# Expert weights of the tile loop fetched from DRAM per tile into a ring of eight buffers, in place of a resident SBUF copy selected by the Vector engine

A Trainium2 kernel in raw Bass, reviewed for correctness before it was run.

## The reference

~~~python
import numpy as np
import jax
import jax.numpy as jnp
def _softmax(x, axis=-1):
    return jax.nn.softmax(x, axis=axis)
def _gelu(x):
    return jax.nn.gelu(x, approximate=True)
def _silu(x):
    return jax.nn.silu(x)
def _sigmoid(x):
    return jax.nn.sigmoid(x)
def _layernorm(x, axis=-1, eps=1e-05):
    m = jnp.mean(x, axis=axis, keepdims=True)
    v = jnp.var(x, axis=axis, keepdims=True)
    return (x - m) / jnp.sqrt(v + eps)
def _scatter_add(tgt, idx, src, axis=0):
    return tgt.at[idx].add(src)
def _segment_sum(src, seg, n):
    return jax.ops.segment_sum(src, seg, n)
kernel_name = 'mk_metaformer_d1_conv_nchw512_r4_29a44b'
def setup_inputs(seed: int=0):
    np.random.seed(seed)
    _w = jnp.asarray
    def _rec_inputs():
        import jax
        import jax.numpy as jnp
        _gk = jax.random.key(seed)
        x = -0.0003482 + 1 * jax.random.normal(jax.random.fold_in(_gk, 1), (4, 128, 24, 24), jnp.float32)
        return x
    x = _rec_inputs()
    def _L0_conv_setup():
        import jax, jax.numpy as jnp
        import numpy as np
        HEADS = 8
        DIM = 128
        SCALE = (DIM // HEADS) ** (-0.5)
        key = jax.random.key(seed)
        k1, k2, k3, k4 = jax.random.split(key, 4)
        B, C, H, W = (4, DIM, 24, 24)
        x = jax.random.normal(k1, (B, C, H, W), dtype=jnp.float32)
        w_qkv = jax.random.normal(k2, (3 * DIM, DIM), dtype=jnp.float32) * DIM ** (-0.5)
        w_out = jax.random.normal(k3, (DIM, DIM), dtype=jnp.float32) * DIM ** (-0.5)
        b_out = jax.random.normal(k4, (DIM,), dtype=jnp.float32) * 0.01
        return {'x': x, 'w_qkv': w_qkv, 'w_out': w_out, 'b_out': b_out}
    _L0_conv_all = _L0_conv_setup()
    _L0_conv_in = {k: v for k, v in _L0_conv_all.items() if k in ('w_qkv', 'w_out', 'b_out')}
    del _L0_conv_all
    def _L0_ffn_setup():
        import jax, jax.numpy as jnp
        import numpy as np
        K = 2
        key = jax.random.key(seed)
        k1, k2, k3, k4 = jax.random.split(key, 4)
        B, L, D, H, E = (8, 256, 128, 256, 16)
        x = jax.random.normal(k1, (B, L, D), dtype=jnp.float32)
        W_gate = jax.random.normal(k2, (D, E), dtype=jnp.float32) * 0.02
        W1 = jax.random.normal(k3, (E, D, H), dtype=jnp.float32) * 0.02
        W2 = jax.random.normal(k4, (E, H, D), dtype=jnp.float32) * 0.02
        return {'x': x, 'W_gate': W_gate, 'W1': W1, 'W2': W2}
    _L0_ffn_all = _L0_ffn_setup()
    _L0_ffn_in = {k: v for k, v in _L0_ffn_all.items() if k in ('W_gate', 'W1', 'W2')}
    del _L0_ffn_all
    return {'x': x, 'L0_conv_w_qkv': _L0_conv_in['w_qkv'], 'L0_conv_w_out': _L0_conv_in['w_out'], 'L0_conv_b_out': _L0_conv_in['b_out'], 'L0_ffn_W_gate': _L0_ffn_in['W_gate'], 'L0_ffn_W1': _L0_ffn_in['W1'], 'L0_ffn_W2': _L0_ffn_in['W2']}
def reference(x, L0_conv_w_qkv, L0_conv_w_out, L0_conv_b_out, L0_ffn_W_gate, L0_ffn_W1, L0_ffn_W2):
    import jax
    import jax.numpy as jnp
    def _L0_conv_ref(x, w_qkv, w_out, b_out):
        import jax, jax.numpy as jnp
        import numpy as np
        HEADS = 8
        DIM = 128
        SCALE = (DIM // HEADS) ** (-0.5)
        b, c, h, w = x.shape
        heads = HEADS
        d = c // heads
        qkv = jnp.einsum('bchw,oc->bohw', x, w_qkv)
        qkv = qkv.reshape(b, 3, heads, d, h, w)
        qkv = jnp.transpose(qkv, (1, 0, 2, 4, 5, 3))
        q, k, v = (qkv[0], qkv[1], qkv[2])
        dots = jnp.einsum('bhxid,bhxjd->bhxij', q, k) * SCALE
        attn = jax.nn.softmax(dots, axis=-1)
        out = jnp.einsum('bhxij,bhxjd->bhxid', attn, v)
        out = jnp.transpose(out, (0, 1, 4, 2, 3)).reshape(b, heads * d, h, w)
        out = jnp.einsum('bchw,oc->bohw', out, w_out) + b_out[None, :, None, None]
        return out
    def _L0_ffn_ref(x, W_gate, W1, W2):
        import jax, jax.numpy as jnp
        import numpy as np
        K = 2
        B, L, D = x.shape
        E = W_gate.shape[1]
        xf = x.reshape(-1, D)
        T = xf.shape[0]
        probs = jax.nn.softmax(xf @ W_gate, axis=-1)
        top_g, top_i = jax.lax.top_k(probs, K)
        gates = jnp.zeros((T, E), dtype=x.dtype).at[jnp.arange(T)[:, None], top_i].set(top_g)
        def step(y, params):
            W1e, W2e, ge = params
            h = jax.nn.gelu(xf @ W1e, approximate=False)
            return (y + ge[:, None] * (h @ W2e), None)
        y0 = jnp.zeros((T, D), dtype=x.dtype)
        y, _ = jax.lax.scan(step, y0, (W1, W2, gates.T))
        return y.reshape(B, L, D)
    def _gn(v, G=32, eps=1e-05):
        B_, C_, H_, W_ = v.shape
        g = v.reshape(B_, G, C_ // G, H_, W_)
        m = jnp.mean(g, axis=(2, 3, 4), keepdims=True)
        s = jnp.var(g, axis=(2, 3, 4), keepdims=True)
        return ((g - m) / jnp.sqrt(s + eps)).reshape(v.shape)
    def _ln_c(v, eps=1e-06):
        m = jnp.mean(v, axis=1, keepdims=True)
        s = jnp.var(v, axis=1, keepdims=True)
        return (v - m) / jnp.sqrt(s + eps)
    def _ln_t(v, eps=1e-05):
        m = jnp.mean(v, axis=-1, keepdims=True)
        s = jnp.var(v, axis=-1, keepdims=True)
        return (v - m) / jnp.sqrt(s + eps)
    def _to_tokens(v):
        B_, C_, H_, W_ = v.shape
        return v.reshape(B_, C_, H_ * W_).transpose(0, 2, 1)
    def _from_tokens(t, like):
        B_, C_, H_, W_ = like.shape
        return t.transpose(0, 2, 1).reshape(B_, C_, H_, W_)
    x = x + _L0_conv_ref(_ln_c(x), L0_conv_w_qkv, L0_conv_w_out, L0_conv_b_out)
    t = _to_tokens(x)
    t = t + _L0_ffn_ref(_ln_t(t), L0_ffn_W_gate, L0_ffn_W1, L0_ffn_W2)
    x = _from_tokens(t, x)
    return x
_drawn_inputs = setup_inputs
def setup_inputs(seed=0):
    import zlib
    import numpy as np
    out = dict(_drawn_inputs(seed))
    spreads = {}
    factors = {'L0_conv_b_out': 5.786, 'L0_ffn_W_gate': 8.0, 'L0_ffn_W1': 8.0, 'L0_ffn_W2': 8.0}
    for name, (base, spread) in spreads.items():
        noise = np.random.default_rng([zlib.crc32(name.encode()), seed]).standard_normal(out[name].shape)
        drawn = base * np.exp(spread * noise) if base else spread * noise
        out[name] = jnp.asarray(drawn.astype(out[name].dtype))
    for name, factor in factors.items():
        out[name] = (out[name] * factor).astype(out[name].dtype)
    return out
~~~

## The kernel before

This version passed the check below.

Parts that the change does not touch are left out, as marked.

~~~python
from contextlib import ExitStack
import numpy as np
import concourse.bass as bass
from concourse import mybir
F32 = mybir.dt.float32
BF16 = mybir.dt.bfloat16
I32 = mybir.dt.int32
U32 = mybir.dt.uint32
ALU = mybir.AluOpType
ACT = mybir.ActivationFunctionType
AX = mybir.AxisListType
P = 128
B, C, H, W = 4, 128, 24, 24
HEADS = 8
HD = C // HEADS
SCALE = HD ** -0.5
E = 16
HID = 256
NHALF = HID // P
EPS_C = 1e-6
EPS_T = 1e-5
TOK = B * H * W
TOPK = 2
RG = 4
WP = 32
GT = RG * W
HF = 2
HQ = HEADS // HF
NP = HEADS // 2
GROUPS = [4, 4, 4, 4, 4, 4]
NCH = len(GROUPS)
FIRST = [sum(GROUPS[:k]) for k in range(NCH)]
NGX = max(GROUPS)
CTX = NGX * GT
NBLK = TOK // P
DONE = [0] + [(FIRST[k] + GROUPS[k]) * GT // P for k in range(NCH)]
NBX = max(DONE[k + 1] - DONE[k] for k in range(NCH))
TS = 128
CAP = 2560
IDC, E0C, G0C, DGC, NMC, RSC = (C + i for i in range(6))
RW = C + 6
RA = E + RW
NT = (TOPK * TOK + E * (TS - 1)) // TS
XB = 8
WB = 4
HEAD = NT % XB
LOOPS = NT // XB - 1
E2 = 2 * E
YROWS = TOPK * TOK
WARM = 6
IN_RANGE = "clamped where the tile table is worked out"
SKIP = 8192
WCOLS = HID + NHALF * C
TLC = E + C
def build(nc, x, w_qkvT, w_out, w_outT, b_out, w_gate, w12, out):
    x_v = x.rearrange("b c h w -> c b (h w)")
    out_v = out.rearrange("b c h w -> c b (h w)")
    slots = nc.dram_tensor("slots", (E * CAP, RW), F32, kind="Internal").ap()
    y_rows = nc.dram_tensor("y_rows", (YROWS, C), F32, kind="Internal").ap()
    ctx = ExitStack()
    with ctx:
        def sb(name, shape, dt=F32):
            return ctx.enter_context(nc.sbuf_tensor(name, shape, dt))
        def sem(name):
            return ctx.enter_context(nc.semaphore(name))
        x_sb = sb("x_sb", [P, TOK])
        xb_sb = sb("xb_sb", [P, TOK])
        o_all = sb("o_all", [P, TOK])
        wT = sb("wT", [P, 3, C])
        wout_sb = sb("wout_sb", [P, C])
        bo = sb("bo", [P, 1])
        wg = sb("wg", [P, E])
        w_sb = sb("w_sb", [P, E, WCOLS])
        id_rows = sb("id_rows", [P, TLC])
        wgc, ident = id_rows[:, 0:E], id_rows[:, E:]
        pj_rows = sb("pj_rows", [P, TLC])
        cmat = sb("cmat", [P, P])
        avg = sb("avg", [P, P])
        tri = sb("tri", [P, P], BF16)
        ones = sb("ones", [P, P], BF16)
        hmask = sb("hmask", [P, HEADS])
        kmask = sb("kmask", [P, HQ])
        hscale = sb("hscale", [P, HF, HQ])
        pmask = sb("pmask", [P, 2])
        iota_e = sb("iota_e", [P, E], U32)
        ebase = sb("ebase", [1, E])
        ebase_b = sb("ebase_b", [1, E], BF16)
        zero_c = sb("zero_c", [P, 1])
        eps_c = sb("eps_c", [P, 1])
        eps_t = sb("eps_t", [P, 1])
        lnv = sb("lnv", [P, CTX])
        lnv2 = sb("lnv2", [P, NBX])
        zeros = sb("zeros", [P, 512], BF16)
        pad_rows = sb("pad_rows", [P, RW])
        sq = [sb(f"sq{i}", [P, CTX]) for i in range(2)]
        rstd = sb("rstd", [P, CTX])
        xn = [sb(f"xn{i}", [P, NGX * RG * WP]) for i in range(2)]
        qs = [sb(f"qs{i}", [P, NGX * RG * WP]) for i in range(2)]
        km = [sb(f"km{i}", [P, HQ, CTX]) for i in range(2)]
        vs = [sb(f"vs{i}", [P, NGX * C]) for i in range(2)]
        NSX = HF * NGX * HQ
        mx = sb("mx", [P, NSX])
        den = sb("den", [P, NSX])
        rden = sb("rden", [P, NSX])
        es = [sb(f"es{i}", [P, NSX * W]) for i in range(2)]
        ex = [sb(f"ex{i}", [P, NSX, WP]) for i in range(2)]
        exT = [sb(f"exT{i}", [P, NSX, WP]) for i in range(2)]
# ... lines 108 to 143 left out
        vals = sb("vals", [P, 3])
        offs_i = sb("offs_i", [P, 2, NT], I32)
        rowoff, woff = offs_i[:, 0, :], offs_i[:, 1, :]
        skip = sb("skip", [P, NT])
        ecol = sb("ecol", [P, NT])
        we = [sb(f"we{i}", [P, WCOLS]) for i in range(WB)]
        xs = [sb(f"xs{i}", [P, RW]) for i in range(XB)]
        xq = [sb(f"xq{i}", [P, TS]) for i in range(2)]
# ... lines 152 to 157 left out
        FB = 4
        YB = [(m, min(m + FB, NBLK)) for m in range(0, NBLK, FB)]
        yk = sb("yk", [P, NBLK, TOPK * C])
        ysum = sb("ysum", [P, NBLK, C])
        tT = o_all
        fin = x_sb
        ps = ctx.enter_context(nc.psum_tensor("ps", [P, 8 * 512], F32))
        def bank(i, n=512, p=P):
            return ps[0:p, i * 512:i * 512 + n]
        XC_Q, VAR_K, S0, POS_B, AV0, V_B, TR_B = 0, 1, 2, 3, 4, 4, 6
        CNT = ps[0:P, 5 * 512:5 * 512 + E2]
        TAB = ps[0:P, 5 * 512 + 128:5 * 512 + 128 + 3 * NT]
        def ct(k):
            return GROUPS[k] * GT
        def cols(k):
            return slice(FIRST[k] * GT, (FIRST[k] + GROUPS[k]) * GT)
        def blocks(k):
            return range(DONE[k], DONE[k + 1])
        def nblk(k):
            return DONE[k + 1] - DONE[k]
        def s_view(k):
            return ps[:, S0 * 512:(S0 + 2) * 512].rearrange("p (f n) -> p f n", f=HF)[:, :, 0:GROUPS[k] * HQ * W] \
                .rearrange("p f (a j) -> p f a j", j=W)
        def pos_view(k):
            return bank(POS_B, nblk(k) * E)
        def av_view(k):
            return ps[:, AV0 * 512:(AV0 + 4) * 512].rearrange("p (r n) -> p r n", r=RG)[:, :, 0:2 * GROUPS[k] * W] \
                .rearrange("p r (a n) -> p r a n", a=2)
        s_cst = sem("s_cst")
        s_cstv = sem("s_cstv")
        s_carrier = sem("s_carrier")
        s_masks = sem("s_masks")
        s_xin = [sem(f"s_xin{i}") for i in range(3)]
        s_wqkv = sem("s_wqkv")
        s_wout = sem("s_wout")
        s_wg = sem("s_wg")
        s_bo = sem("s_bo")
        s_wl = sem("s_wl")
        s_pre = sem("s_pre")
        s_wgc = sem("s_wgc")
        s_wtp = sem("s_wtp")
        s_wt = sem("s_wt")
        s_v = sem("s_v")
        s_xc = sem("s_xc")
        s_sq = sem("s_sq")
        s_var = sem("s_var")
        s_xn = sem("s_xn")
        s_qp = sem("s_qp")
        s_kp = sem("s_kp")
        s_q = sem("s_q")
        s_km = sem("s_km")
        s_vp = sem("s_vp")
        s_vs = sem("s_vs")
        s_s = sem("s_s")
        s_sub = sem("s_sub")
        s_e = sem("s_e")
        s_et = sem("s_et")
        s_av = sem("s_av")
        s_av0 = sem("s_av0")
        s_o = sem("s_o")
        s_xb = sem("s_xb")
        s_lg = sem("s_lg")
        s_tl = sem("s_tl")
        s_m0 = sem("s_m0")
        s_oh = sem("s_oh")
        s_gx = sem("s_gx")
        s_pos = sem("s_pos")
        s_pr = sem("s_pr")
        s_macc = sem("s_macc")
        s_meta = sem("s_meta")
        s_scat = [sem(f"s_scat{i}") for i in range(2)]
        s_cnt = sem("s_cnt")
        s_facts = sem("s_facts")
        s_tabp = sem("s_tabp")
        s_tab = sem("s_tab")
        s_ld = [sem(f"s_ld{i}") for i in range(XB)]
        s_xq = sem("s_xq")
        s_trx = sem("s_trx")
        s_xT = sem("s_xT")
        s_h = sem("s_h")
        s_g = sem("s_g")
        s_is1 = sem("s_is1")
        s_ret = sem("s_ret")
        s_we = sem("s_we")
        s_yp = sem("s_yp")
        s_y = sem("s_y")
        s_ysc = [sem(f"s_ysc{i}") for i in range(XB)]
        s_yk = [sem(f"s_yk{i}") for i in range(len(YB))]
        s_ys0 = sem("s_ys0")
        s_ys = sem("s_ys")
        s_yt = sem("s_yt")
        s_fin = sem("s_fin")
        s_out = sem("s_out")
        s_rs, s_mx, s_den, s_rden, s_nrm, s_bst, s_bmv, s_rs2, s_m8, s_i8, s_dm, s_rg, s_lnv, s_lnv2, s_mt, s_df = [
            sem(f"s_{k}") for k in (
                "rs", "mx", "den", "rden", "nrm", "bst", "bmv", "rs2", "m8", "i8", "dm", "rg", "lnv", "lnv2", "mt", "df")]
        NCST = 13
        def has(k):
            return 0 <= k < NCH
        XCUT = [0, 576, 1152, TOK]
        def xpiece(k):
            return next(i for i in range(3) if cols(k).stop <= XCUT[i + 1])
        def tiles(eng, step, last=NT):
            for j in range(HEAD):
                step(0, j)
            with eng.Fori(0, LOOPS) as i:
                for j in range(HEAD, HEAD + XB):
                    step(i, j)
            for t in range(HEAD + LOOPS * XB, last):
                step(0, t)
        def used(i, j):
            return i * 16 + 16 * (j // XB + 1)
        block = ctx.enter_context(nc.Block())
        @block.sync
        def _(sp):
            sp.dma_start(x_sb[:, 0:576], x_v[:, 0, :]).then_inc(s_xin[0], 16)
            sp.dma_start(wT[:, :, :], w_qkvT.rearrange("c (a o) -> c a o", a=3)).then_inc(s_wqkv, 16)
            sp.dma_start(x_sb[:, 576:1152], x_v[:, 1, :]).then_inc(s_xin[1], 16)
            sp.dma_start(x_sb[:, 1152:].rearrange("c (b n) -> c b n", b=2), x_v[:, 2:, :]).then_inc(s_xin[2], 16)
            sp.wait_ge(s_cstv, 2)
            sp.wait_ge(s_xin[2], 16)
            sp.dma_start(slots.rearrange("(e p) w -> p e w", e=E)[0:TS, :, :],
                         pad_rows[:, :].unsqueeze(1).broadcast_to([P, E, RW])).then_inc(s_pre, 16)
            sp.dma_start(w_sb[:, :, :], w12.rearrange("e d n -> d e n")).then_inc(s_wl, 16)
            early = -(-(TOPK * DONE[NCH - 1] * P - E * (TS - 1)) // TS)
            sp.wait_ge(s_tab, 1)
            sp.wait_ge(s_scat[0], 16 * TOPK * DONE[NCH - 1])
            def load(off, i, j):
                sp.dma_start(xs[j % XB][:, :], slots[bass.DynSlice(off, TS), :]).then_inc(s_ld[j % XB], 16)
            def offsets(t, n):
                return nc.values_load_multi_w_load_instructions(
                    rowoff[0:1, bass.ds(t, n)], engines=(sp.engine,), min_val=0, max_val=E * CAP - TS,
                    skip_runtime_bounds_check_because=IN_RANGE)[1]
            for j0 in range(0, XB, 4):
                for j, off in enumerate(offsets(j0, 4)):
                    load(off, 0, j0 + j)
            def reload(i, j, off):
                t = i * XB + j
                if j + XB == early:
                    sp.wait_ge(s_scat[1], 16 * TOPK * (NBLK - DONE[NCH - 1]))
                sp.wait_ge(s_xq, t + 1)
                sp.wait_ge(s_ret, t + 1)
                load(off, i, j)
            for j, off in enumerate(offsets(XB, HEAD)):
                reload(0, j, off)
            with sp.Fori(0, LOOPS) as i:
                for j, off in enumerate(offsets(i * XB + HEAD + XB, XB)):
                    reload(i, HEAD + j, off)
            for b in range(XB):
                sp.wait_ge(s_ysc[b], 16 * len(range(b, NT, XB)))
            y_v = y_rows.rearrange("(n p k) d -> p n (k d)", k=TOPK, p=P)
            for b, (n0, n1) in enumerate(YB):
                sp.dma_start(yk[:, n0:n1, :], y_v[:, n0:n1, :]).then_inc(s_yk[b], 16)
            for b in range(B):
                sp.wait_ge(s_fin, -(-(b + 1) * (TOK // B) // (FB * P)))
                sp.dma_start(out_v[:, b, :], fin[:, b * (TOK // B):(b + 1) * (TOK // B)]).then_inc(s_out, 16)
            sp.wait_ge(s_out, 16 * B)
        @block.gpsimd
        def _(pool):
            g = nc.gpsimd
            g.memset(ident, 0.0).then_inc(s_cst, 1)
            g.memset(tri[:, :], 0.0).then_inc(s_cst, 1)
            g.memset(hmask[:, :], 1.0).then_inc(s_cst, 1)
            pool.wait_ge(s_cst, 3)
            g.affine_select(out=ident, in_=ident, compare_op=ALU.not_equal, fill=1.0,
                            base=0, pattern=[[-1, P]], channel_multiplier=1).then_inc(s_cst, 1)
            g.affine_select(out=tri[:, :], in_=tri[:, :], compare_op=ALU.is_ge, fill=1.0,
                            base=0, pattern=[[-1, P]], channel_multiplier=1).then_inc(s_cst, 1)
            g.affine_select(out=hmask[:, :], in_=hmask[:, :], compare_op=ALU.is_ge, fill=0.0,
                            base=0, pattern=[[-HD, HEADS]], channel_multiplier=1).then_inc(s_cst, 1)
            pool.wait_ge(s_cst, 6)
            g.affine_select(out=hmask[:, :], in_=hmask[:, :], compare_op=ALU.is_ge, fill=0.0,
                            base=HD - 1, pattern=[[HD, HEADS]], channel_multiplier=-1).then_inc(s_cst, 1)
            exact = dict(allow_small_or_imprecise_dtypes=True)
            g.iota(iota_e[:, :], pattern=[[1, E]], base=0, channel_multiplier=0).then_inc(s_cst, 1)
            g.iota(ebase[:, :], pattern=[[CAP, E]], base=0, channel_multiplier=0, **exact).then_inc(s_cst, 1)
            g.iota(iota_s[:, :], pattern=[[0, 1]], base=0, channel_multiplier=TS, **exact).then_inc(s_cst, 1)
            g.iota(iota_p[:, :], pattern=[[0, 1]], base=0, channel_multiplier=1, **exact).then_inc(s_cst, 1)
            g.iota(trow[:, :, E + IDC], pattern=[[TOPK * P, NBLK]], base=0, channel_multiplier=TOPK, **exact)
            g.iota(case_e[:, :, :], pattern=[[0, 2], [1, E]], base=0, channel_multiplier=0, **exact).then_inc(s_cst, 1)
            g.memset(case_row[:, :, :], 0.0).then_inc(s_cst, 1)
            g.memset(macc[:, :, :], 0.0)
            def with_bias(k):
                pool.wait_ge(s_xin[xpiece(k)], 16)
                g.tensor_scalar(xb_sb[:, cols(k)], x_sb[:, cols(k)], bo[:, 0:1], None, ALU.add).then_inc(s_xb, 1)
            def add_counts(k):
                pool.wait_ge(s_oh, k + 1)
# ... lines 345 to 352 left out
            def scatter_rows(k):
                pool.wait_ge(s_meta, k + 1)
                pool.sem_inc(s_carrier, 1)
                for b in blocks(k):
                    if b == DONE[k] + 1 and k + 2 < NCH:
                        pool.wait_ge(s_av, k + 3)
                    for j in range(TOPK):
                        g.indirect_dma_start(
                            out=slots[:, :], out_offset=bass.IndirectOffsetOnAxis(ap=dest[:, b, j:j + 1], axis=0),
                            in_=trow[:, b, E:RA], in_offset=None).then_inc(s_scat[k // (NCH - 1)], 16)
            pool.wait_ge(s_bo, 16)
            for k in range(NCH):
# ... lines 365 to 370 left out
            def scatter_outputs(i, j):
# ... lines 372 to 374 left out
                g.indirect_dma_start(
                    out=y_rows[:, :], out_offset=bass.IndirectOffsetOnAxis(ap=ret[b][:, 0:1], axis=0),
                    in_=y_sb[b][:, :], in_offset=None,
                    bounds_check=YROWS - 1, oob_is_err=False).then_inc(s_ysc[b], 16)
            tiles(pool, scatter_outputs)
        @block.scalar
        def _(act):
# ... lines 382 to 438 left out
            def gate_exps(k):
                act.wait_ge(s_m0, k + 1)
                for i, b in enumerate(blocks(k)):
                    a.activation(junk[:, i, :], trow[:, b, 0:E], ACT.Exp, bias=nb0[:, i:i + 1],
                                 scale=trow[:, b, E + RSC:E + RSC + 1], accum_out=esum[:, i:i + 1])
# ... lines 444 to 472 left out
            def normed(i, j):
                act.wait_ge(s_ld[j % XB], used(i, j))
                a.activation(xq[j % 2][:, :], xs[j % XB][:, 0:C], ACT.Identity, bias=xs[j % XB][:, NMC:NMC + 1],
                             scale=xs[j % XB][:, RSC:RSC + 1]).then_inc(s_xq, 1)
# ... lines 477 to 483 left out
            def tile(i, j):
                last = isinstance(i, int)
                if not last or j + 2 < NT:
                    take_xT(i, j + 2)
                if not last or j + 3 < NT:
                    normed(i, j + 3)
                if not last or j + 1 < NT:
                    gelu(i, j + 1)
            normed(0, 0)
# ... lines 493 to 499 left out
        def _(dve):
# ... lines 501 to 506 left out
            dve.wait_ge(s_cstv, 1)
            v.memset(pad_rows[:, IDC:IDC + 1], float(SKIP))
            v.memset(avg[:, :], 1.0 / C)
            dve.wait_ge(s_cst, 7)
            for f in range(HF):
                v.tensor_scalar(hscale[:, f, :], hmask[:, f * HQ:(f + 1) * HQ], SCALE, None,
                                ALU.mult).then_inc(s_masks, 1)
            v.tensor_reduce(pmask[:, :], hmask[:, :].rearrange("c (p a) -> c a p", a=2), AX.X,
                            ALU.add).then_inc(s_masks, 1)
            dve.wait_ge(s_masks, 3)
            v.tensor_tensor(kmask[:, :], hscale[:, 0, :], hscale[:, 1, :], ALU.add)
            v.tensor_scalar(cmat[:, :], ident, -1.0 / C, None, ALU.add).then_inc(s_cstv, 1)
            v.memset(ones[:, :], 1.0)
            v.memset(one_e[:, :], 1.0)
# ... lines 521 to 527 left out
            def layer_norm(k, c):
                dve.wait_ge(s_rs, k + 1)
                v.tensor_tensor(xn[c][:, 0:GROUPS[k] * P].rearrange("p (g a j) -> p a g j", a=RG, j=WP)[:, :, :, 0:W],
                                bank(XC_Q, ct(k)).rearrange("p (a g j) -> p a g j", a=RG, j=W),
                                rstd[:, 0:ct(k)].rearrange("p (a g j) -> p a g j", a=RG, j=W),
                                ALU.mult).then_inc(s_xn, 1)
            def row_max(k):
                ng = GROUPS[k]
# ... lines 536 to 554 left out
            def normalise(k, c):
                n = HF * GROUPS[k] * HQ
                dve.wait_ge(s_rden, k + 1)
                v.tensor_tensor(ex[c][:, 0:n, 0:W], ex[c][:, 0:n, 0:W],
                                rden[:, 0:n].unsqueeze(2).broadcast_to([P, n, W]), ALU.mult).then_inc(s_nrm, 1)
            def turn(k, c):
                n = HF * GROUPS[k] * HQ
# ... lines 562 to 564 left out
            def attn_out(k):
                dve.wait_ge(s_av0, k + 1)
                v.scalar_tensor_tensor(o_all[:, cols(k)].rearrange("p (r n) -> p r n", r=RG), av_view(k)[:, :, 1, :],
                                       pmask[:, 1:2], av0[:, 0:ct(k)].rearrange("p (r n) -> p r n", r=RG),
                                       ALU.mult, ALU.add).then_inc(s_o, 1)
            def token_stats(k):
                dve.wait_ge(s_tl, k + 1)
                for i, b in enumerate(blocks(k)):
                    last = v.bn_stats(bst[:, i, :], trow[:, b, E:E + C])
                last.then_inc(s_bst, 1)
# ... lines 575 to 578 left out
            def best_values(k):
                dve.wait_ge(s_tl, k + 1)
                for i, b in enumerate(blocks(k)):
                    last = v.max(m8[:, i, :], trow[:, b, 0:E])
                last.then_inc(s_m8, 1)
            def best_experts(k):
                dve.wait_ge(s_m8, k + 1)
                for i, b in enumerate(blocks(k)):
                    last = v.max_index(i8[:, i, :], m8[:, i, :], trow[:, b, 0:E])
                last.then_inc(s_i8, 1)
# ... lines 589 to 598 left out
            def gate_terms(k):
# ... lines 600 to 602 left out
                dve.wait_ge(s_dm, k + 1)
                v.tensor_tensor(dmr[:, 0:n], dm[:, 0:n], rs2, ALU.mult)
                v.scalar_tensor_tensor(nb0[:, 0:n], m8[:, 0:n, 0], -1.0, rs2, ALU.mult, ALU.mult).then_inc(s_m0, 1)
                v.scalar_tensor_tensor(trow[:, DONE[k]:DONE[k + 1], E + NMC], bmv[:, 0:n, 0], -1.0, rs2, ALU.mult,
                                       ALU.mult)
            def places(k):
                n = nblk(k)
                dve.wait_ge(s_pos, k + 1)
                v.tensor_tensor(prod[:, 0:n, :, :], oh[:, DONE[k]:DONE[k + 1], :, :],
                                pos_view(k).rearrange("p (b e) -> p b e", e=E).unsqueeze(2)
                                .broadcast_to([P, n, TOPK, E]), ALU.mult).then_inc(s_pr, 1)
                dve.wait_ge(s_pr, k + 1)
                v.tensor_reduce(destf[:, 0:n, :], prod[:, 0:n, :, :], AX.X, ALU.add).then_inc(s_df, 1)
            def gates(k):
# ... lines 617 to 623 left out
                v.scalar_tensor_tensor(trow[:, DONE[k]:DONE[k + 1], E + DGC], e2[:, 0:n], -1.0, rg[:, 0:n], ALU.add,
                                       ALU.mult).then_inc(s_meta, 1)
            step_no = [0]
            def then(*steps_of_one_level):
# ... lines 628 to 631 left out
            def tile_list():
                dve.wait_ge(s_cnt, 1)
                cnt_ps = CNT.rearrange("p (a e) -> p a e", a=2)
                then(v.tensor_copy(case_cnt[:, :, :], cnt_ps[:, 1:2, :].broadcast_to([P, 2, E])),
                     v.tensor_copy(nt_i[:, 0, :], cnt_ps[:, 0, :]),
                     v.tensor_scalar(nt_i[:, 1, :], cnt_ps[:, 1, :], float(TS - 1), None, ALU.add))
                then(v.tensor_scalar(nt_i[:, :, :], nt_i[:, :, :], TS.bit_length() - 1, None, ALU.logical_shift_right))
                then(v.tensor_copy(case_nt[:, :, :], nt_i[:, :, :]))
                then(v.tensor_tensor(case_nt[:, 1, :], case_nt[:, 1, :], case_nt[:, 0, :], ALU.subtract),
                     v.tensor_scalar(case_row[:, 1, :], case_nt[:, 0, :], float(TS), None, ALU.mult))
                then(v.tensor_tensor_scan(ct_f[:, :], one_e[:, :], case_nt[:, :, :].rearrange("p a e -> p (a e)"),
                                          0.0, ALU.mult, ALU.add))
                past = facts[:, 0, 1:]
                then(v.tensor_scalar(past, ct_f[:, :], iota_p[:, 0:1], None, ALU.is_le))
                then(v.tensor_tensor(facts[:, 1, 1:], past, case_nt[:, :, :].rearrange("p a e -> p (a e)"), ALU.mult),
                     v.tensor_tensor(mine[:, 1:], past[:, 0:E2 - 1], past[:, 1:], ALU.subtract),
                     v.tensor_scalar(mine[:, 0:1], past[:, 0:1], -1.0, 1.0, ALU.mult, ALU.add))
                then(v.tensor_tensor(facts[:, 2, 1:], mine[:, :], case_cnt[:, :, :].rearrange("p a e -> p (a e)"),
                                     ALU.mult),
                     v.tensor_tensor(facts[:, 3, 1:], mine[:, :], case_row[:, :, :].rearrange("p a e -> p (a e)"),
                                     ALU.mult),
                     v.tensor_tensor(facts[:, 4, 1:], mine[:, :], case_e[:, :, :].rearrange("p a e -> p (a e)"),
                                     ALU.mult))
                then(v.tensor_reduce(sums5[:, :], facts[:, :, :], AX.X, ALU.add))
                case, first, count, row, expert = (sums5[:, k:k + 1] for k in range(5))
                then(v.scalar_tensor_tensor(list_row[:, :], first, -float(TS), iota_s[:, :], ALU.mult, ALU.add),
                     v.tensor_scalar(none[:, :], case, float(E2), float(TS), ALU.is_equal, ALU.mult))
                then(v.tensor_tensor(list_row[:, :], list_row[:, :], row, ALU.add))
                then(v.scalar_tensor_tensor(start[:, :], count, -float(TS), list_row[:, :], ALU.add, ALU.min))
                then(v.tensor_scalar(start[:, :], start[:, :], 0.0, None, ALU.max))
                v.scalar_tensor_tensor(vals[:, 0:1], expert, float(CAP), start[:, :], ALU.mult, ALU.add)
                v.tensor_copy(vals[:, 1:2], expert)
                v.tensor_scalar(vals[:, 2:3], list_row[:, :], start[:, 0:1], none[:, 0:1], ALU.subtract,
# ... lines 665 to 667 left out
                if has(n - 2):
                    turn(n - 2, c)
                if has(n - 3):
                    best_values(n - 3)
                    token_stats(n - 3)
                    best_experts(n - 3)
                if has(n - 1):
                    row_max(n - 1)
                if has(n - 3):
                    gate_terms(n - 3)
                if has(n - 1):
                    row_less_max(n - 1, o)
                if has(n - 3):
                    one_hot(n - 3)
                if has(n):
                    layer_norm(n, c)
                if has(n - 2):
                    attn_out(n - 2)
                if has(n - 1):
                    row_sum(n - 1, o)
                if n == NCH + 2:
                    tile_list()
                if has(n - 3):
                    places(n - 3)
                if has(n - 1):
                    row_scale(n - 1)
                if has(n - 3):
                    gates(n - 3)
                if has(n - 1):
                    normalise(n - 1, o)
            for n in range(NCH + 3):
                step(n)
            dve.wait_ge(s_tabp, 1)
            v.tensor_copy(rowoff, TAB[:, 0:NT]).then_inc(s_tab, 1)
            v.tensor_scalar(woff, TAB[:, NT:2 * NT], float(WCOLS), None, ALU.mult).then_inc(s_tab, 1)
            v.tensor_copy(ecol[:, :], TAB[:, NT:2 * NT]).then_inc(s_tab, 1)
            v.tensor_scalar(skip[:, :], TAB[:, 2 * NT:], iota_p[:, 0:1], float(SKIP), ALU.is_gt,
                            ALU.mult).then_inc(s_tab, 1)
            dve.wait_ge(s_tab, 4)
            w_flat = w_sb[:, :, :].rearrange("p e n -> p (e n)")
            def expert_offset(t):
                return nc.values_load_multi_w_load_instructions(
                    woff[0:1, bass.ds(t, 1)], engines=(dve.engine,), min_val=0, max_val=(E - 1) * WCOLS,
                    skip_runtime_bounds_check_because=IN_RANGE)[1][0]
            def ahead(i, j):
                b, t = j % XB, i * XB + j
                v.tensor_copy(we[j % WB][:, :], w_flat[:, bass.ds(expert_offset(t), WCOLS)]).then_inc(s_we, 1)
                dve.wait_ge(s_ld[b], used(i, j))
                if j >= XB:
                    dve.wait_ge(s_ysc[b], used(i, j - XB))
                elif not isinstance(i, int):
                    dve.wait_ge(s_ysc[b], i * 16)
                v.tensor_scalar(is1[j % 2][:, :], xs[b][:, E0C:E0C + 1], ecol[:, bass.ds(t, 1)], None,
                                ALU.not_equal).then_inc(s_is1, 1)
                dve.wait_ge(s_is1, t + 1)
                v.scalar_tensor_tensor(gate[b][:, :], is1[j % 2][:, :], xs[b][:, DGC:DGC + 1],
                                       xs[b][:, G0C:G0C + 1], ALU.mult, ALU.add)
                v.scalar_tensor_tensor(ret[b][:, :], is1[j % 2][:, :], skip[:, bass.ds(t, 1)],
                                       xs[b][:, IDC:IDC + 1], ALU.add, ALU.add).then_inc(s_ret, 1)
            def gated(i, j):
                dve.wait_ge(s_yp, i * XB + j + 1)
                v.tensor_scalar(y_sb[j % XB][:, :], bank(6 + j % 2, C), gate[j % XB][:, :], None,
                                ALU.mult).then_inc(s_y, 1)
            def tile(i, j):
                gated(i, j)
                if not isinstance(i, int) or j + 3 < NT:
                    ahead(i, j + 3)
            dve.wait_ge(s_wl, 16)
            for j in range(3):
                ahead(0, j)
            tiles(dve, tile)
            def both(b, n0, n1):
                dve.wait_ge(s_yk[b], 16)
                v.tensor_tensor(ysum[:, n0:n1, :], yk[:, n0:n1, 0:C], yk[:, n0:n1, C:],
                                ALU.add).then_inc(s_ys0, 1)
                dve.wait_ge(s_ys0, b + 1)
                v.tensor_tensor(ysum[:, n0:n1, :], ysum[:, n0:n1, :], trow[:, n0:n1, E:E + C],
                                ALU.add).then_inc(s_ys, 1)
            def last_copy(b, n0, n1):
                dve.wait_ge(s_yt, b + 1)
                v.tensor_copy(fin[:, n0 * P:n1 * P], ps[:, n0 * P:n1 * P]).then_inc(s_fin, 1)
            both(0, *YB[0])
            for b in range(len(YB)):
                if b + 1 < len(YB):
                    both(b + 1, *YB[b + 1])
                last_copy(b, *YB[b])
        @block.tensor
        def _(pe):
            mm = nc.tensor.matmul
            pe.wait_ge(s_cstv, 1)
            for _ in range(WARM):
                mm(bank(7), zeros[:, 0:P], zeros[:, :], start=True, stop=True)
            pe.wait_ge(s_cst, NCST)
            pe.wait_ge(s_cstv, 2)
            def gate_weights():
                pe.wait_ge(s_wg, 16)
                mm(bank(S0, E), cmat[:, :], wg[:, :], start=True, stop=True).then_inc(s_wtp, 1)
                pe.wait_ge(s_wout, 32)
                pe.wait_ge(s_wgc, 1)
                mm(bank(S0 + 1, E), wout_sb[:, :], wgc, start=True, stop=True).then_inc(s_wtp, 1)
                pe.wait_ge(s_wt, 1)
            def centre(k):
# ... lines 770 to 778 left out
            def xn_cols(k, c):
                return xn[c][:, 0:GROUPS[k] * RG * WP].rearrange("p (a w) -> p a w", w=WP)[:, :, 0:W]
            def query_proj(k, c):
                pe.wait_ge(s_wqkv, 16)
# ... lines 783 to 830 left out
            def token_major(k):
                pe.wait_ge(s_o, k + 1)
                pe.wait_ge(s_xb, k + 1)
                for i, b in enumerate(blocks(k)):
                    dst = ps[:, TR_B * 512 + i * TLC:TR_B * 512 + (i + 1) * TLC]
                    mm(dst, o_all[:, b * P:(b + 1) * P], pj_rows[:, :], start=True, stop=False)
                    last = mm(dst, xb_sb[:, b * P:(b + 1) * P], id_rows[:, :], start=False, stop=True)
                last.then_inc(s_lg, 1)
            def places(k):
# ... lines 840 to 847 left out
                if k > 0:
                    for i in range(NBX):
                        mm(pos, ones[:, :], macc[:, i, :].unsqueeze(1).broadcast_to([P, n, E]), start=False, stop=False)
                for i, b in enumerate(blocks(k)):
                    if i + 1 < n:
                        for j in range(TOPK):
# ... lines 854 to 872 left out
            def step(n):
                c, o = n % 2, (n + 1) % 2
                if has(n):
                    variance(n, c)
                if n == 0:
                    gate_weights()
                if has(n - 2):
                    attend(n - 2, c)
                if n == NCH + 2:
                    counts()
                if has(n - 3):
                    places(n - 3)
                if has(n):
                    query_proj(n, c)
                    key_proj(n, c)
                if has(n - 2):
                    token_major(n - 2)
                if has(n + 1):
                    centre(n + 1)
                if has(n):
                    value_rows(n, c)
                    scores(n, c)
            centre(0)
            for n in range(NCH + 3):
                step(n)
            pe.wait_ge(s_facts, 1)
            for k in range(3):
                last = mm(TAB[:, k * NT:(k + 1) * NT], vals[0:NT, k:k + 1].broadcast_to([NT, P]),
                          ident[0:NT, 0:NT], start=True, stop=True)
            last.then_inc(s_tabp, 1)
            def rows_T(i, j):
                pe.wait_ge(s_xq, i * XB + j + 1)
                nc.tensor.transpose(bank(j % 2, TS), xq[j % 2][:, :], ident).then_inc(s_trx, 1)
            def hidden(i, j):
                pe.wait_ge(s_we, i * XB + j + 1)
                pe.wait_ge(s_xT, i * XB + j + 1)
                for f in range(NHALF):
                    last = mm(ps[:, (2 + j % 2) * 512 + f * TS:(2 + j % 2) * 512 + (f + 1) * TS],
                              we[j % WB][:, f * P:(f + 1) * P], xT[j % 2][:, :], start=True, stop=True)
                last.then_inc(s_h, 1)
            def outputs(i, j):
                if isinstance(i, int) and j == NT - 1:
                    pe.wait_ge(s_y, NT - 2)
                pe.wait_ge(s_g, i * XB + j + 1)
                for f in range(NHALF):
                    last = mm(bank(6 + j % 2, C), hT[j % 2][:, f, :],
                              we[j % WB][:, HID + f * C:HID + (f + 1) * C], start=(f == 0), stop=(f == NHALF - 1))
                last.then_inc(s_yp, 1)
            def tile(i, j):
                last = isinstance(i, int)
                if not last or j + 2 < NT:
                    rows_T(i, j + 2)
                if not last or j + 1 < NT:
                    hidden(i, j + 1)
                outputs(i, j)
            rows_T(0, 0)
            rows_T(0, 1)
            hidden(0, 0)
            tiles(pe, tile)
            pe.wait_ge(s_y, NT)
            for b, (n0, n1) in enumerate(YB):
                pe.wait_ge(s_ys, b + 1)
                for m in range(n0, n1):
                    last = nc.tensor.transpose(ps[:, m * P:(m + 1) * P], ysum[:, m, :], ident)
                last.then_inc(s_yt, 1)
_INS = ["x", "w_qkvT", "w_out", "w_outT", "b_out", "w_gate", "w12"]
def kernel(**inputs):
    import concourse.bacc as bacc
    from concourse.bass_utils import run_bass_kernel_spmd
    w1, w2 = inputs["L0_ffn_W1"], inputs["L0_ffn_W2"]
    halves = np.asarray(w2).reshape(E, NHALF, P, C).transpose(0, 2, 1, 3).reshape(E, P, NHALF * C)
    laid = {
# ... lines 945 to 949 left out
        "w_gate": inputs["L0_ffn_W_gate"],
        "w12": np.concatenate([np.asarray(w1), halves], axis=2),
    }
    nc = bacc.Bacc("TRN2", target_bir_lowering=False, num_devices=1)
    arrays, args = {}, []
    for name in _INS:
        a = np.ascontiguousarray(laid[name])
        arrays[f"in_{name}"] = a
        args.append(nc.dram_tensor(f"in_{name}", a.shape, mybir.dt.from_np(a.dtype), kind="ExternalInput").ap())
    out = nc.dram_tensor("out_x", (B, C, H, W), F32, kind="ExternalOutput").ap()
    build(nc, *args, out)
    r = run_bass_kernel_spmd(nc, [arrays], core_ids=[0])
    return r.results[0]["out_x"]
~~~

## The change

The kernel used to hold all sixteen experts' weights in `w_sb`, and the Vector engine copied the wanted expert into `we` for every tile. This version drops `w_sb` and lets the sync queue load each tile's 128×512 weight block directly from `w12`, using row offsets `woff` read into registers. The ring grows to eight buffers with one DMA semaphore each, so weights arrive several tiles ahead. The Vector engine is freed from a 512-column copy per tile, and about 24 KiB per partition of SBUF is released.

~~~diff
--- before.py
+++ after.py
@@ -41,9 +41,10 @@
 RW = C + 6
 RA = E + RW
 NT = (TOPK * TOK + E * (TS - 1)) // TS
 XB = 8
-WB = 4
+WB = XB
+WA = 4
 HEAD = NT % XB
 LOOPS = NT // XB - 1
 E2 = 2 * E
 YROWS = TOPK * TOK
@@ -69,9 +70,8 @@
         wT = sb("wT", [P, 3, C])
         wout_sb = sb("wout_sb", [P, C])
         bo = sb("bo", [P, 1])
         wg = sb("wg", [P, E])
-        w_sb = sb("w_sb", [P, E, WCOLS])
         id_rows = sb("id_rows", [P, TLC])
         wgc, ident = id_rows[:, 0:E], id_rows[:, E:]
         pj_rows = sb("pj_rows", [P, TLC])
         cmat = sb("cmat", [P, P])
@@ -191,9 +191,8 @@
         s_wqkv = sem("s_wqkv")
         s_wout = sem("s_wout")
         s_wg = sem("s_wg")
         s_bo = sem("s_bo")
-        s_wl = sem("s_wl")
         s_pre = sem("s_pre")
         s_wgc = sem("s_wgc")
         s_wtp = sem("s_wtp")
         s_wt = sem("s_wt")
@@ -237,9 +236,9 @@
         s_h = sem("s_h")
         s_g = sem("s_g")
         s_is1 = sem("s_is1")
         s_ret = sem("s_ret")
-        s_we = sem("s_we")
+        s_we = [sem(f"s_we{i}") for i in range(WB)]
         s_yp = sem("s_yp")
         s_y = sem("s_y")
         s_ysc = [sem(f"s_ysc{i}") for i in range(XB)]
         s_yk = [sem(f"s_yk{i}") for i in range(len(YB))]
@@ -277,33 +276,53 @@
             sp.wait_ge(s_cstv, 2)
             sp.wait_ge(s_xin[2], 16)
             sp.dma_start(slots.rearrange("(e p) w -> p e w", e=E)[0:TS, :, :],
                          pad_rows[:, :].unsqueeze(1).broadcast_to([P, E, RW])).then_inc(s_pre, 16)
-            sp.dma_start(w_sb[:, :, :], w12.rearrange("e d n -> d e n")).then_inc(s_wl, 16)
             early = -(-(TOPK * DONE[NCH - 1] * P - E * (TS - 1)) // TS)
-            sp.wait_ge(s_tab, 1)
+            sp.wait_ge(s_tab, 2)
             sp.wait_ge(s_scat[0], 16 * TOPK * DONE[NCH - 1])
             def load(off, i, j):
                 sp.dma_start(xs[j % XB][:, :], slots[bass.DynSlice(off, TS), :]).then_inc(s_ld[j % XB], 16)
             def offsets(t, n):
                 return nc.values_load_multi_w_load_instructions(
                     rowoff[0:1, bass.ds(t, n)], engines=(sp.engine,), min_val=0, max_val=E * CAP - TS,
                     skip_runtime_bounds_check_because=IN_RANGE)[1]
-            for j0 in range(0, XB, 4):
-                for j, off in enumerate(offsets(j0, 4)):
-                    load(off, 0, j0 + j)
+            def experts(t, n):
+                return nc.values_load_multi_w_load_instructions(
+                    woff[0:1, bass.ds(t, n)], engines=(sp.engine,), min_val=0, max_val=(E - 1) * P,
+                    skip_runtime_bounds_check_because=IN_RANGE)[1]
+            w_rows = w12.rearrange("e d n -> (e d) n")
+            def weights(off, i, j):
+                sp.dma_start(we[j % WB][:, :], w_rows[bass.DynSlice(off, P), :]).then_inc(s_we[j % WB], 16)
+            rows, ws = offsets(0, WA), experts(0, WA)
+            for j in range(WA):
+                load(rows[j], 0, j)
+                weights(ws[j], 0, j)
+            for j, off in enumerate(offsets(WA, XB - WA)):
+                load(off, 0, WA + j)
             def reload(i, j, off):
                 t = i * XB + j
                 if j + XB == early:
                     sp.wait_ge(s_scat[1], 16 * TOPK * (NBLK - DONE[NCH - 1]))
                 sp.wait_ge(s_xq, t + 1)
                 sp.wait_ge(s_ret, t + 1)
                 load(off, i, j)
-            for j, off in enumerate(offsets(XB, HEAD)):
-                reload(0, j, off)
+            rows, ws = offsets(XB, HEAD), experts(WA, HEAD)
+            for j in range(HEAD):
+                reload(0, j, rows[j])
+                weights(ws[j], 0, j + WA)
+            for j, off in enumerate(experts(HEAD + WA, XB - HEAD - WA)):
+                weights(off, 0, HEAD + WA + j)
             with sp.Fori(0, LOOPS) as i:
-                for j, off in enumerate(offsets(i * XB + HEAD + XB, XB)):
-                    reload(i, HEAD + j, off)
+                rows, ws = offsets(i * XB + HEAD + XB, XB), experts(i * XB + XB, XB)
+                for j in range(XB):
+                    reload(i, HEAD + j, rows[j])
+                    sp.wait_ge(s_yp, i * XB + j + 1)
+                    weights(ws[j], i, XB + j)
+            for j, off in enumerate(experts(XB * (LOOPS + 1), NT - XB * (LOOPS + 1))):
+                t = XB * (LOOPS + 1) + j
+                sp.wait_ge(s_yp, t - WB + 1)
+                weights(off, 0, t)
             for b in range(XB):
                 sp.wait_ge(s_ysc[b], 16 * len(range(b, NT, XB)))
             y_v = y_rows.rearrange("(n p k) d -> p n (k d)", k=TOPK, p=P)
             for b, (n0, n1) in enumerate(YB):
@@ -698,21 +717,15 @@
             for n in range(NCH + 3):
                 step(n)
             dve.wait_ge(s_tabp, 1)
             v.tensor_copy(rowoff, TAB[:, 0:NT]).then_inc(s_tab, 1)
-            v.tensor_scalar(woff, TAB[:, NT:2 * NT], float(WCOLS), None, ALU.mult).then_inc(s_tab, 1)
+            v.tensor_scalar(woff, TAB[:, NT:2 * NT], float(P), None, ALU.mult).then_inc(s_tab, 1)
             v.tensor_copy(ecol[:, :], TAB[:, NT:2 * NT]).then_inc(s_tab, 1)
             v.tensor_scalar(skip[:, :], TAB[:, 2 * NT:], iota_p[:, 0:1], float(SKIP), ALU.is_gt,
                             ALU.mult).then_inc(s_tab, 1)
             dve.wait_ge(s_tab, 4)
-            w_flat = w_sb[:, :, :].rearrange("p e n -> p (e n)")
-            def expert_offset(t):
-                return nc.values_load_multi_w_load_instructions(
-                    woff[0:1, bass.ds(t, 1)], engines=(dve.engine,), min_val=0, max_val=(E - 1) * WCOLS,
-                    skip_runtime_bounds_check_because=IN_RANGE)[1][0]
             def ahead(i, j):
                 b, t = j % XB, i * XB + j
-                v.tensor_copy(we[j % WB][:, :], w_flat[:, bass.ds(expert_offset(t), WCOLS)]).then_inc(s_we, 1)
                 dve.wait_ge(s_ld[b], used(i, j))
                 if j >= XB:
                     dve.wait_ge(s_ysc[b], used(i, j - XB))
                 elif not isinstance(i, int):
@@ -731,9 +744,8 @@
             def tile(i, j):
                 gated(i, j)
                 if not isinstance(i, int) or j + 3 < NT:
                     ahead(i, j + 3)
-            dve.wait_ge(s_wl, 16)
             for j in range(3):
                 ahead(0, j)
             tiles(dve, tile)
             def both(b, n0, n1):
@@ -903,9 +915,9 @@
             def rows_T(i, j):
                 pe.wait_ge(s_xq, i * XB + j + 1)
                 nc.tensor.transpose(bank(j % 2, TS), xq[j % 2][:, :], ident).then_inc(s_trx, 1)
             def hidden(i, j):
-                pe.wait_ge(s_we, i * XB + j + 1)
+                pe.wait_ge(s_we[j % WB], used(i, j))
                 pe.wait_ge(s_xT, i * XB + j + 1)
                 for f in range(NHALF):
                     last = mm(ps[:, (2 + j % 2) * 512 + f * TS:(2 + j % 2) * 512 + (f + 1) * TS],
                               we[j % WB][:, f * P:(f + 1) * P], xT[j % 2][:, :], start=True, stop=True)
~~~

## The check

The check is the build for the chip, then a run in the instruction-level simulator with its race detector on. The run must end, and the outputs must be finite and agree with the reference within bounds. The ways it can end:

A. it passes
B. a data race: two accesses to the same memory (SBUF, PSUM or DRAM) that nothing orders, a PSUM bank conflict among them
C. a semaphore race: a wait that different increments can meet, or an increment or clear that is not ordered with a wait and can change what the wait sees
D. deadlock or hang: instructions wait on each other for ever, whether the build finds the cycle, the simulator stops, or the run times out
E. NaN or inf turns up in an output or on the way
F. wrong values: finite, but they differ from the reference by more than the check allows
G. a read of memory that was never written or still holds another tile's data, or an access out of bounds
H. the build refuses the kernel: no space, an operand or instruction that the hardware rules do not allow, or a check of the builder such as low-precision accumulation
I. the chip stops the program with an error

## The review, before the run

Constants: NT = 51, HEAD = 3, LOOPS = 5, WB = XB = 8, WA = 4.

**PSUM banks 6 and 7 (least trusted).** `outputs` on PE writes `bank(6 + j % 2, C)`; `gated` on DVE reads it. Tile t reuses the bank of tile t-2, so `outputs(t)` must follow `gated(t-2)`. The only explicit wait on the DVE in `outputs` is `if isinstance(i, int) and j == NT - 1: pe.wait_ge(s_y, NT - 2)`, for tile 50 alone.

Before, the other tiles were ordered indirectly. PE runs `hidden(t+1)` before `outputs(t)`, and `hidden(t+1)` waited for `s_we >= t+2`. DVE made that increment in `ahead(t+1)`, which its in-order queue places after `gated(t-2)`. Tile 50 has no following `hidden`, which explains its special wait.

Now `hidden` waits on `s_we[j % WB]`, which a DMA increments. Paths from DVE back to PE that remain:
- Weights t+1 in the SP loop are issued after `reload`, which waits on `s_ret`. That proves only `ahead(t-4)`, hence `gated(t-7)`.
- Rows t+2 wait for `s_ret >= t-5`, which is weaker still.
- `s_xT`, `s_xq` and `s_g` come from ACT. Its visible waits are on loads, and the left-out lines presumably wait on PE. If ACT waited on `s_y`, the tile-50 wait would not be needed.
- `s_y` otherwise leads to GpSimd and, after the tile loop, to PE, and `s_ysc` to DVE and the end of SP.

The first instance is `outputs(0, 2)` against `gated(0, 0)`, both on bank 6. Weights 0 to 3 and rows 0 to 7 are issued without waiting for DVE tile work, so nothing orders that matmul write after the DVE read. The Trainium skill's "PSUM — Partial Sum Buffer" says the hardware does not arbitrate a TensorE write against a VectorE read in one bank and quadrant. The DVE may usually be quick enough, but a race detector needs only the missing edge.

**`we` ring.** Writers are SP DMAs; readers are `hidden` and `outputs`. Weights t ≥ 8 wait for `s_yp >= t-7`, so `outputs(t-8)` has finished. Safe.

**`s_we` counts.** Loads cover 0–3, 4–6, 7, 8–47 (five trips of eight) and 48–50: 51 in all. Each slot gets 16 per use, and `used(i, j)` equals 16·(t//8+1). The next DMA on a slot follows `s_yp`, hence follows PE's wait. No mixed increments.

**Row loads.** They cover 0–7, 8–10 and 11–50, as before.

**Deadlock.** The loop's `reload` of row 8i+j+11 needs tile 8i+j finished by DVE. By then weights up to 8i+j+7 are issued, while PE needs at most `hidden(8i+j+1)` to finish that tile. The later `s_yp >= 8i+j+1` is already met. Weights 4–7 wait only for `s_xq` and `s_ret` up to 3, which tile preparation supplies. Safe.

**Offsets.** `woff` is expert·128, at most 1920, and `w_rows` is [2048, 512], so it stays in bounds. The layout equals the old `w_sb[:, e, :]`. `s_tab >= 2` covers both tables on the in-order DVE. The last dynamic slices end at 48, 51 and 51.

**Other rings.** Banks 0/1 are covered by `s_xT`, and banks 2/3 by `s_g` in the preceding `outputs`. `hT` is covered by PE order plus `s_h`. `y_sb`, `gate` and `ret` are covered by `s_ysc`.

**Space and registers.** SBUF falls by 32 KiB and grows by 8 KiB. SP now holds sixteen loaded values live in its loop, up from eight; register pressure is a small build risk.

**Numerics and NaN.** The same fp32 weights reach the same matmuls, and every `we` buffer is fully written before use.

Chances: A 4%, B 85%, C 2%, D 2%, E 0.5%, F 1%, G 0.5%, H 4.5%, I 0.5%.

Forecast: B.

## The result

The version failed with a data race.

~~~text
PsumBankConflict: PSUM bank conflict (core 0): PE WRITE(ps) and the earlier DVE READ(ps) both use PSUM bank 6, partitions 0-31, and nothing orders them: the earlier instruction is DVE instruction #252 and engine PE is only synchronized with DVE instructions through #240. Two engines may not access one 2048-byte PSUM bank within the same 32-partition quadrant at the same time, reads included and whether or not their bytes overlap (here partitions 0-127 on DVE and 0-127 on PE): the bank is one single-ported RAM per partition and the hardware does not arbitrate. On trn2 the NEFF runs to completion and NRT reports TRAINIUM_NC_ERROR_TYPE_PSUM_COLLISION (NRT_EXEC_COMPLETED_WITH_ERR, code 1004), a colliding read can return corrupted data and a colliding Activation or DVE write is mostly dropped; measured for every pairing of a PE write, an Activation read or write and a DVE read or write in one block, clean across quadrants and across banks. Order the two with a semaphore wait, or put them on different banks. (neuron-cc's scheduler fences such pairs, in a pass concourse does not run; Tile serializes the accesses to each PSUM bank.)
Prior Instruction I-1489 : DVE TensorScalarPtr wait:S[s_yp]>=1 out=[dt.float32@y_sb0_set:[[128, 128], [1, 128]]] in=[dt.float32@ps_set+3072:[[4096, 128], [1, 128]], dt.float32@gate0_set:[[1, 128], [1, 1]]] op0=AluOpType.mult reverse0=False op1=AluOpType.bypass reverse1=False apply_transpose=False is_tensor_scalar_addr=False is_scalar_tensor_tensor=False is_tensor_tensor_scan=False negate_second_output=False  update:S[s_y]++1
Current Instruction I-2648 :  PE Matmult wait:S[s_g]>=3 out=[dt.float32@ps_set+3072:[[4096, 128], [1, 128]]] in=[dt.float32@we2_set+256:[[512, 128], [1, 128]], dt.float32@hT0_set:[[256, 128], [1, 128]]] start_tensor_calc=True stop_tensor_calc=False tile_size=(128, 128) tile_position=(0, 0) 
~~~

## The repair

A later version passed the same check. Against the failing version:

~~~diff
--- before.py
+++ after.py
@@ -917,20 +917,20 @@
                 nc.tensor.transpose(bank(j % 2, TS), xq[j % 2][:, :], ident).then_inc(s_trx, 1)
             def hidden(i, j):
                 pe.wait_ge(s_we[j % WB], used(i, j))
                 pe.wait_ge(s_xT, i * XB + j + 1)
                 for f in range(NHALF):
                     last = mm(ps[:, (2 + j % 2) * 512 + f * TS:(2 + j % 2) * 512 + (f + 1) * TS],
                               we[j % WB][:, f * P:(f + 1) * P], xT[j % 2][:, :], start=True, stop=True)
                 last.then_inc(s_h, 1)
             def outputs(i, j):
-                if isinstance(i, int) and j == NT - 1:
-                    pe.wait_ge(s_y, NT - 2)
+                if j > 1:
+                    pe.wait_ge(s_y, i * XB + j - 1)
                 pe.wait_ge(s_g, i * XB + j + 1)
                 for f in range(NHALF):
                     last = mm(bank(6 + j % 2, C), hT[j % 2][:, f, :],
                               we[j % WB][:, HID + f * C:HID + (f + 1) * C], start=(f == 0), stop=(f == NHALF - 1))
                 last.then_inc(s_yp, 1)
             def tile(i, j):
                 last = isinstance(i, int)
                 if not last or j + 2 < NT:
                     rows_T(i, j + 2)
~~~

## Why

**What the message names.** The PE instruction waits for `S[s_g]>=3` and reads `we2_set+256` and `hT0_set`. That is the f = 0 matmul of `outputs` for tile 2, writing `bank(6 + j % 2, C)` = bank 6. The DVE instruction waits for `S[s_yp]>=1`, reads `ps_set+3072` (6·512, bank 6) and writes `y_sb0_set`. That is `gated` for tile 0. With NT = 51 and XB = 8, HEAD is 3, so both lie in the unrolled head, before the hardware loop.

**How it was ordered before.** Tiles t and t-2 share a bank, so `outputs(t)` must follow `gated(t-2)`. In PE order `hidden(t+1)` stands before `outputs(t)`. It used to run `pe.wait_ge(s_we, i * XB + j + 1)`, here `s_we >= t+2`. That increment was on the DVE copy `v.tensor_copy(we[j % WB][:, :], ...).then_inc(s_we, 1)` in `ahead(t+1)`. In DVE code order, `tile` calls `gated(i, j)` first and `ahead(i, j + 3)` second, so `ahead(t+1)` comes after `gated(t-2)`. The weight semaphore thus also reported that the output bank had been read. Tile 50 has no `hidden(51)`, which is why it had its own `pe.wait_ge(s_y, NT - 2)`.

**What broke it.** The change deletes the DVE copy and lets SP's DMA increment `s_we[j % WB]`. Weights 0 to 3 are issued after `sp.wait_ge(s_tab, 2)`, and neither they nor rows 0 to 7 wait for any DVE tile work. So `hidden(3)` no longer implies `gated(0)`.

The message's numbers agree. Suppose only data instructions are numbered and #240 is the `woff` write, the second `s_tab` increment. Then `ecol` and `skip` are #241 and #242, three calls of `ahead` with three instructions each are #243 to #251, and `gated(0)` is #252. The tool prints exactly #240 and #252. The numbering rule itself is inferred.

In tiles 3 to 49, the visible SP waits on `s_ret` prove at most `gated(t-7)`; tile 50 still had its own wait. The same edge is therefore missing there by reading the printed lines, but the run stopped at the pair it reported.

**The repair.** It replaces the tile-50 wait with

`if j > 1:` / `pe.wait_ge(s_y, i * XB + j - 1)`

`s_y` rises once per `gated`, so `s_y >= t-1` means `gated(0)` to `gated(t-2)` have completed. Tile 2 waits for 1. The loop trips have j from 3 to 10, so they always wait. Tile 50 waits for 49, the same value as the removed line.

The wait cannot block itself. `gated(t-2)` needs `s_yp >= t-1`, raised by `outputs(t-2)`, which is earlier in PE order.

This restores the real dependency and is a cure, not a silencing. The repair diff contains nothing else. The DMA ring, its counts and the offsets are unchanged, and the repaired version passed with them.

**Not settled.** No run shows whether the two accesses would overlap in time, or whether the output values of the failing version were wrong.

## On a chip

Yes, it can do harm. The Trainium skill's "PSUM — Partial Sum Buffer" says a TensorE write and a VectorE read in one bank and quadrant at once raise `PSUM_COLLISION`, with wrong data for the reader; by the code, a late DVE would also find tile 0's result overwritten by tile 2. How often the timing would bring this about on a chip is not shown.

## The review in hindsight

The review forecast B and named the exact pair: `outputs(0, 2)` against `gated(0, 0)` on bank 6.

The deciding step was asking what had ordered the bank's reuse before, and finding that it was the weight semaphore. The review followed `hidden(t+1)`, then `s_we >= t+2`, then `ahead(t+1)`, then `gated(t-2)`. It took the lone `pe.wait_ge(s_y, NT - 2)` as evidence, since tile 50 is the one tile without a following `hidden`.

It then listed the remaining paths from DVE back to PE and worked out how far each reached. For the left-out ACT lines it said it was presuming, and gave a reason. The parts it called safe, including the `we` ring, the `s_we` counts, the SP waits of the deadlock argument and the offsets, stand unchanged in the version that passed. No real flaw shows.

## What to carry to other kernels

When work moves from a compute engine to a DMA, list every ordering that the old instruction's semaphore carried, not only the buffer it filled. On an in-order compute engine, an increment attached to an engine instruction also proves that the engine instructions before it are done (an increment on a sequencer nop does not by itself, and DMAs issued from that engine are not covered); a DMA's increment does not prove that for work its issuer never waited on or drained. For each PSUM bank that is used again, find the wait that orders the new matmul after the last read. A special wait for only the last tile is a hint that the other tiles rely on an indirect one.
